# A change to a kernel

A Trainium2 kernel in raw Bass. Each change is traced through the code before it is run; then its result is given, and at the end why.

## The inputs

From the reference program:

~~~python
kernel_name = 'mk_cond_seq_d1_seqx_r2_8b4419'
_drawn_inputs = setup_inputs
def setup_inputs(seed: int=0):
    np.random.seed(seed)
    _w = jnp.asarray
    def _rec_inputs():
        import jax
        import jax.numpy as jnp
        _rk = jax.random.key(seed)
        x = -0.0003929 + 0.9999 * jax.random.normal(jax.random.fold_in(_rk, 1), (4, 1024, 512), jnp.float32)
        _lenS = 1024 - jax.random.randint(jax.random.fold_in(_rk, 7), (4,), 0, max(1, 1024 // 4) + 1, jnp.int32)
        _lenS2 = 1024 - jax.random.randint(jax.random.fold_in(_rk, 8), (4,), 0, max(1, 1024 // 4) + 1, jnp.int32)
        cond_256 = -0.0209273 + 1.04763 * jax.random.normal(jax.random.fold_in(_rk, 11), (4, 128), jnp.float32)
        return (x, cond_256)
    x, cond_256 = _rec_inputs()
    def _L0_cond_setup():
        import jax, jax.numpy as jnp
        import numpy as np
        EPS = 1e-06
        def act_quant(x):
            scale = 127.0 / jnp.clip(jnp.max(jnp.abs(x), axis=-1, keepdims=True), 1e-05, None)
            return jnp.clip(jnp.round(x * scale), -128.0, 127.0) / scale
        def weight_quant(w):
            scale = 1.0 / jnp.clip(jnp.mean(jnp.abs(w)), 1e-05, None)
            return jnp.clip(jnp.round(w * scale), -1.0, 1.0) / scale
        key = jax.random.key(seed)
        k0, k1, k2, k3, k4 = jax.random.split(key, 5)
        B, S, D, FF, C = (4, 2048, 512, 2048, 128)
        return {'x': jax.random.normal(k0, (B, S, D), jnp.float32), 'cond': jax.random.normal(k1, (B, C), jnp.float32), 'norm_w': jax.random.normal(k2, (D, C), jnp.float32) * 0.02, 'up_w': jax.random.normal(k3, (2 * FF, D), jnp.float32) * 0.02, 'down_w': jax.random.normal(k4, (D, FF), jnp.float32) * 0.02}
    _L0_cond_all = _L0_cond_setup()
    _L0_cond_in = {k: v for k, v in _L0_cond_all.items() if k in ('norm_w', 'up_w', 'down_w')}
    del _L0_cond_all
    return {'x': x, 'cond_256': cond_256, 'L0_cond_norm_w': _L0_cond_in['norm_w'], 'L0_cond_up_w': _L0_cond_in['up_w'], 'L0_cond_down_w': _L0_cond_in['down_w']}
def setup_inputs(seed=0):
    import zlib
    import numpy as np
    out = dict(_drawn_inputs(seed))
    spreads = {}
    factors = {}
    for name, (base, spread) in spreads.items():
        noise = np.random.default_rng([zlib.crc32(name.encode()), seed]).standard_normal(out[name].shape)
        drawn = base * np.exp(spread * noise) if base else spread * noise
        out[name] = jnp.asarray(drawn.astype(out[name].dtype))
    for name, factor in factors.items():
        out[name] = (out[name] * factor).astype(out[name].dtype)
    return out
~~~

## The kernel

This version passes the check below. Parts that the changes do not touch are left out, as marked.

~~~python
import math
from contextlib import ExitStack
import concourse.bass as bass
from concourse import mybir
P = 128
ALU = mybir.AluOpType
ACT = mybir.ActivationFunctionType
F32 = mybir.dt.float32
I32 = mybir.dt.int32
FP16 = mybir.dt.float16
BF16 = mybir.dt.bfloat16
AX = mybir.AxisListType
ROUND = 1.5 * 2.0 ** 23
EXPONENT = 0x7F800000
RSQRT_SEED = 0x5F3759DF
W_TOP = 2.0 ** 14
X_TOP = 2.0 ** 8
EPS = 1e-6
QMAX = 127.0
CLIP = 1e-5
OA22, OA11, OA12, OS1, OS2, OS3, OS4 = range(7)
XB11, XT1, XT2, XT3, XB21, XB22, XN4 = range(7)
NOP = 7
# ... lines 24 to 32 left out
):
    T, D = x_rows.shape
    NB, _, cols = x_cols.shape
    C, B = cond_t.shape
    J = up_t.shape[0]
    KT = D // P
    TB = T // NB
    HB = TB // 2
    TT = TB // P
    WJ = 2 * KT * P
    WO = NOP * 2 * P
    WA = 3 * 2 * P
    WS = 4 * 2 * P
    XO = NOP * 2 * HB
    PER_B = NB // B
    DC = WJ // D
    ND = J // DC
    NJ = NB * J
    LS = 4
    RS = 3
    NV = 3
    NG = 2
    assert C == P and TB == 512 and D == 512 and cols == KT * TB and J == 16 and WJ == DC * D and NB == 8
    x_rows = x_rows.rearrange("(b p i) d -> b p (i d)", p=P, i=TT)
    out = out.rearrange("(b p i) d -> b p (i d)", p=P, i=TT)
    Q_ORDER = [*range(2, J), 0, 1]
    Q_AT = {j: k for k, j in enumerate(Q_ORDER)}
    Q_FIRST = 3
    Q_COUNT = (2, 1, 1) * 4
    def h_home(b, j):
        return J + j if j < 2 and b % 2 == 1 else j
    with ExitStack() as ctx:
        def sb(name, shape, dt):
            return ctx.enter_context(nc.sbuf_tensor(name, shape, dt))
        def sem(name):
            return ctx.enter_context(nc.semaphore(name))
        lo_dram = nc.dram_tensor("w_lo_dram", [J, P, WO], FP16, kind="Internal").ap()
        w_hi = sb("w_hi", [P, J * WO], FP16)
        w_lo = sb("w_lo", [P, LS * WO], FP16)
        w_unscale = sb("w_unscale", [P, J], F32)
        dw = sb("dw", [P, J * D], BF16)
        sums = sb("sums", [P, 2 * WS], F32)
        xt = sb("xt", [P, KT, TB], F32)
        xs = sb("xs", [P, 2, D], F32)
        res = sb("res", [P, 2, D], F32)
        ta = sb("ta", [P, 2, HB], F32)
        tb = sb("tb", [P, 2, HB], F32)
        x_hi = sb("x_hi", [P, 2 * XO], FP16)
        x_lo = sb("x_lo", [P, 2 * XO], FP16)
        g = sb("g", [P, 3, TB], F32)
        p5 = sb("p5", [P, 2, HB], F32)
        h = sb("h", [P, (J + 2) * TB], F32)
        h_max = sb("h_max", [P, TB], F32)
        q = sb("q", [P, J * TB], BF16)
        raw = [q[:, k * 4 * TB:(k + 1) * 4 * TB].bitcast(F32) for k in range(RS)]
        junk = [q[:, 12 * TB + k * WJ:12 * TB + (k + 1) * WJ] for k in range(2)]
        down_raw = [sums[:, k * WJ:(k + 1) * WJ] for k in range(2)]
        xs_first = h[:, 8 * TB:12 * TB]
        zeros = h[:, 15 * TB:16 * TB].bitcast(BF16)[:, 0:TB]
        q_last = w_hi[:, 0:J * TB].bitcast(BF16)
        norm_sb = ta[:].rearrange("p a n -> p (a n)")
        res_late = [ta[:].rearrange("p a n -> p (a n)"), tb[:].rearrange("p a n -> p (a n)"),
                    *[xt[:, k, :] for k in range(KT)]]
        cond_sb = sb("cond_sb", [P, B], F32)
        cs_raw = sb("cs_raw", [P, KT * B], F32)
        cs = sb("cs", [P, KT * B], F32)
        cs_unscale = sb("cs_unscale", [P, 1], F32)
        peak = sb("peak", [P, 3], F32)
# ... lines 101 to 105 left out
        ms = sb("ms", [P, TT], F32)
        rs = sb("rs", [P, TT], F32)
        rs_t = sb("rs_t", [P, TT], F32)
        row_max = sb("row_max", [P, TT], F32)
        row_rec = sb("row_rec", [P, TT], F32)
        row_scale = sb("row_scale", [P, TT], F32)
        dequant = sb("dequant", [P, 2, TT], F32)
        d_sums = sb("d_sums", [P, ND], F32)
# ... lines 114 to 119 left out
        ps_v = ctx.enter_context(nc.psum_tensor("ps_v", [P, NV, TB], F32))
        ps_g = ctx.enter_context(nc.psum_tensor("ps_g", [P, NG, TB], F32))
        ps_y = ctx.enter_context(nc.psum_tensor("ps_y", [P, 2, TB], F32))
        ps_m = ctx.enter_context(nc.psum_tensor("ps_m", [P, TB], F32))
# ... lines 124 to 157 left out
        d_step = sem("d_step")
        d_scale_ready = sem("d_scale_ready")
        d_pass = sem("d_pass")
        dw_ready = sem("dw_ready")
        sumsq_first = sem("sumsq_first")
        sumsq_ready = sem("sumsq_ready")
        rs_step = sem("rs_step")
        rs_ready = sem("rs_ready")
        rs_rows = sem("rs_rows")
        xn_ready = sem("xn_ready")
        t_ready = sem("t_ready")
        x_hi_ready = sem("x_hi_ready")
        x_lo_ready = sem("x_lo_ready")
        pair_ready = sem("pair_ready")
        pair_copied = sem("pair_copied")
        u2_ready = sem("u2_ready")
        g_seeded = sem("g_seeded")
        u3_ready = sem("u3_ready")
        v2_ready = sem("v2_ready")
# ... lines 177 to 183 left out
        row_step = sem("row_step")
        scale_ready = sem("scale_ready")
        dequant_ready = sem("dequant_ready")
        scale_rows = sem("scale_rows")
        scaled_ready = sem("scaled_ready")
        q_ready = sem("q_ready")
        round_step = sem("round_step")
        q_act_ready = sem("q_act_ready")
        y_ready = sem("y_ready")
        y_done = sem("y_done")
        RS_STEPS = 11
        def spread_rs_at(c):
            return J // 2 + 1 if c == 1 else (c - 1) * J
        def rsqrt_at(c):
            return J // 2 if c == 1 else J if c == 2 else (c - 2) * J + 11
        def squares_at(c, i):
            return 3 + i if c == 1 else 12 + i if c == 2 else (c - 2) * J + 6 + i
        def xs_tile(c, i):
            return (c - 1) * TT + i
        def y_tile(c, i):
            return c * TT + i
        def operand(k):
            return {
                XB11: xt[:, 0:2, 0:HB],
                XT1: ta[:],
                XT2: tb[:],
                XT3: xt[:, 0:2, HB:TB],
                XB21: xt[:, 2:4, 0:HB],
                XB22: xt[:, 2:4, HB:TB],
                XN4: ta[:],
            }[k]
        block = ctx.enter_context(nc.Block())
        @block.sync
        def _(sp):
            def load_up(j):
                if j >= RS:
                    sp.wait_ge(wa_ready, j - RS + 1)
                    sp.wait_ge(s_step, 4 * (j - RS + 1))
                sp.dma_start(raw[j % RS], up_t[j]).then_inc(up_loaded[j % RS], 16)
            def store_lo(j):
                sp.wait_ge(ws_ready, j + 1)
                sp.dma_start(lo_dram[j], w_lo[:, (j % LS) * WO:(j % LS + 1) * WO]).then_inc(lo_stored[j % LS], 16)
            def load_lo(n):
                j = n % J
                sp.wait_ge(val_ready, n - LS + 1)
                sp.wait_ge(lo_stored[n % LS], 16 * (J // LS))
                sp.dma_start(w_lo[:, (n % LS) * WO:(n % LS + 1) * WO], lo_dram[j]).then_inc(lo_loaded[n % LS], 16)
            def load_xt(c):
                if c >= 1:
                    sp.wait_ge(x_lo_ready, NOP * c)
                sp.dma_start(xt[:].rearrange("p k n -> p (k n)"), x_cols[c]).then_inc(xt_loaded, 16)
            def load_xs(c, i):
                t = xs_tile(c, i)
                if t >= 2:
                    sp.wait_ge(sumsq_ready, t - 1)
                sp.dma_start(xs[:, t % 2, :], x_rows[c][:, i * D:(i + 1) * D]).then_inc(xs_loaded[t % 2], 16)
            def load_late(k):
                c, i = divmod(NB * TT - 6 + k, TT)
                sp.dma_start(res_late[k], x_rows[c][:, i * D:(i + 1) * D]).then_inc(late_loaded[k], 16)
            def store_late(k):
                u = NB * TT - 6 + k
                c, i = divmod(u, TT)
                sp.wait_ge(y_done, u + 1)
                sp.dma_start(out[c][:, i * D:(i + 1) * D], res_late[k]).then_inc(late_stored, 16)
            def load_res(c, i):
                u = y_tile(c, i)
                if u >= 2:
                    sp.wait_ge(y_stored[u % 2], 16 * (u // 2))
                sp.dma_start(res[:, u % 2, :], x_rows[c][:, i * D:(i + 1) * D]).then_inc(res_loaded[u % 2], 16)
            def store_y(c, i):
                u = y_tile(c, i)
                sp.wait_ge(y_done, u + 1)
                sp.dma_start(out[c][:, i * D:(i + 1) * D], res[:, u % 2, :]).then_inc(y_stored[u % 2], 16)
            def load_down_sum(k):
                if k < 2:
                    sp.wait_ge(ws_ready, J)
                else:
                    sp.wait_ge(d_summed, k - 1)
                sp.dma_start(down_raw[k % 2], down_t[:, k * WJ:(k + 1) * WJ]).then_inc(down_sum_loaded[k % 2], 16)
            def load_down(k):
                if k < 2:
                    sp.wait_ge(d_summed, ND - 1 + k)
                else:
                    sp.wait_ge(dw_ready, k - 1)
                sp.dma_start(down_raw[k % 2], down_t[:, k * WJ:(k + 1) * WJ]).then_inc(down_loaded[k % 2], 16)
# ... lines 269 to 277 left out
            for n in range(NJ):
# ... lines 279 to 291 left out
                if b == 1:
                    if j < 2:
                        load_down_sum(2 * j + 4)
                        load_down_sum(2 * j + 5)
                    if j == 2:
                        load_down(0)
                        load_down(1)
                    if 5 <= j < 5 + ND - 2:
                        load_down(j - 3)
                if j == 0 and 1 <= b < NB - 1:
                    load_xt(b + 1)
                for c in range(1, NB):
                    for i in range(TT):
                        if xs_tile(c, i) >= 2 and n == squares_at(c, i) - 1:
                            load_xs(c, i)
                if b >= 1 and j in (12, 13):
                    load_res(b - 1, j - 12)
                if b >= 2 and j < 4:
                    if j in (1, 2):
                        load_res(b - 2, j + 1)
                    store_y(b - 2, j)
                if b == NB - 1 and j in (4, 5, 6):
                    if j == 4:
                        sp.wait_ge(x_lo_ready, NOP * NB)
                    load_late(2 * (j - 4))
                    load_late(2 * (j - 4) + 1)
                if n + 3 >= J and n + 3 < NJ:
                    load_lo(n + 3)
            store_y(NB - 2, 0)
# ... lines 321 to 327 left out
        def _(pe):
            def product(n, op, xop, bank, half, start=False):
# ... lines 330 to 333 left out
                to = bank[:, half * HB:(half + 1) * HB]
                for kt in range(2):
                    wh = ((j * NOP + op) * 2 + kt) * P
                    wl = (((n % LS) * NOP + op) * 2 + kt) * P
                    xa = (((b % 2) * NOP + xop) * 2 + kt) * HB
                    hi, lo = x_hi[:, xa:xa + HB], x_lo[:, xa:xa + HB]
# ... lines 340 to 343 left out
            def first_pair(n):
                b, j = divmod(n, J)
                if b == 0:
                    pe.wait_ge(wa_ready, j + 1)
                else:
                    pe.wait_ge(lo_loaded[n % LS], 16 * ((n - J) // LS + 1))
                if n >= NV:
# ... lines 351 to 356 left out
            def second(n):
                pe.wait_ge(pair_copied, 2 * (n + 1))
                product(n, OS2, XT2, ps_v[:, n % NV, :], 0).then_inc(u2_ready, 1)
            def third(n):
                pe.wait_ge(g_seeded, n + 1)
                product(n, OS3, XT3, ps_v[:, n % NV, :], 0).then_inc(u3_ready, 1)
            def gates(n):
                bank = ps_g[:, n % NG, :]
                product(n, OA12, XB21, bank, 0)
                product(n, OS4, XB22, bank, 1).then_inc(gate_ready, 1)
            def fourth(n):
                pe.wait_ge(v2_ready, n + 1)
                product(n, OA22, XN4, ps_v[:, n % NV, :], 0).then_inc(val_ready, 1)
            def turn(k, column):
                return pe.transpose(ps_y[:, 1, k * P:(k + 1) * P], column.to_broadcast([P, P]), ident[:])
            def turn_peak(j):
                pe.wait_ge(w_clamped, j + 1)
                if j >= 1:
                    pe.wait_ge(w_step, 2 * j - 1)
                turn(j % 2, peak[:, j % 2:j % 2 + 1]).then_inc(w_rows, 1)
            def spread_rs(c):
                pe.wait_ge(rs_ready, c + 1)
                if c >= 1:
                    pe.wait_ge(xn_ready, c * KT)
                if c >= 3:
                    pe.wait_ge(scaled_ready, (c - 2) * J)
                for i in range(TT):
                    last = pe.transpose(ps_m[:, i * P:(i + 1) * P], rs[:, i:i + 1].to_broadcast([P, P]), ident[:])
                last.then_inc(rs_rows, 1)
            def turn_max(b):
                pe.wait_ge(h_max_ready, (b + 1) * J)
                pe.wait_ge(xn_ready, min(b + 3, NB) * KT)
                pe.wait_ge(scaled_ready, b * J)
                for i in range(TT):
                    last = pe.transpose(ps_m[:, i * P:(i + 1) * P], h_max[:, i * P:(i + 1) * P], ident[:])
                last.then_inc(max_rows, 1)
            def spread_scale(b):
                pe.wait_ge(scale_ready, b + 1)
                for i in range(TT):
                    last = pe.transpose(ps_m[:, i * P:(i + 1) * P], row_scale[:, i:i + 1].to_broadcast([P, P]), ident[:])
                last.then_inc(scale_rows, 1)
            def down(b, i):
                if i == 0:
                    pe.wait_ge(q_ready, (b + 1) * J)
                    if b == 0:
                        pe.wait_ge(dw_ready, ND)
                if y_tile(b, i) >= 2:
                    pe.wait_ge(y_done, y_tile(b, i) - 1)
                for j in range(J):
                    last = pe.matmul(ps_y[:, i % 2, :], q[:, j * TB + i * P:j * TB + (i + 1) * P],
                                     dw[:, j * D:(j + 1) * D], start=(j == 0), stop=(j == J - 1))
                last.then_inc(y_ready, 1)
            pe.wait_ge(consts_loaded, 32)
            for kt in range(KT):
                last = pe.matmul(ps_y[:, 0, kt * B:(kt + 1) * B], norm_sb[:, kt * P:(kt + 1) * P], cond_sb[:],
                                 start=True, stop=True)
            last.then_inc(cs_matmul, 1)
            pe.wait_ge(zeros_ready, 1)
            for k in range(NG):
                pe.matmul(ps_g[:, k, :], zeros[:, 0:P], zeros, start=True, stop=True)
            pe.wait_ge(ident_ready, 2)
            pe.wait_ge(cs_peak, 1)
            turn(2, peak[:, 2:3]).then_inc(cs_rows, 1)
            pe.wait_ge(cs_step, 2)
            turn_peak(0)
            spread_rs(0)
            turn_peak(1)
            for n in range(NJ + 1):
                b, j = divmod(n, J)
                if n < NJ:
                    first_pair(n)
                if n >= 1:
                    third(n - 1)
                    gates(n - 1)
                if b == 0 and j + 2 < J:
                    turn_peak(j + 2)
                if n < NJ:
                    second(n)
                if n >= 1:
                    fourth(n - 1)
                if n == NJ:
                    break
                if n == J + 4:
                    pe.wait_ge(d_sum_ready, 1)
                    turn(3, d_sum[:]).then_inc(d_rows, 1)
                if 1 <= b and j == 2:
                    spread_scale(b - 1)
                for c in range(1, NB):
                    if n == spread_rs_at(c):
                        spread_rs(c)
                if b >= 2 and j < 3:
                    down(b - 2, j + 1)
                if b >= 1 and j == J - 1:
                    down(b - 1, 0)
                if 1 <= b and j == 1:
                    turn_max(b - 1)
            down(NB - 2, 1)
            turn_max(NB - 1)
            down(NB - 2, 2)
            spread_scale(NB - 1)
            down(NB - 2, 3)
            banks = [ps_v[:, 0, :], ps_v[:, 1, :], ps_v[:, 2, :], ps_g[:, 0, :]]
            def last_down(j, i):
                return pe.matmul(banks[i], q_last[:, j * TB + i * P:j * TB + (i + 1) * P],
                                 dw[:, j * D:(j + 1) * D], start=(j == 0), stop=(j == J - 1))
            def quantized(j):
                if j % 2 == 0:
                    pe.wait_ge(q_ready, (NB - 1) * J + j // 2 + 1)
                else:
                    pe.wait_ge(q_act_ready, (j + 1) // 2)
            for j in range(J - 4):
# ... lines 468 to 477 left out
        def _(act):
            def copies(n):
                act.wait_ge(pair_ready, n + 1)
                if n >= NG:
                    act.wait_ge(g_ready, n - NG + 1)
                act.copy(ps_g[:, n % NG, 0:HB], ps_v[:, n % NV, 0:HB]).then_inc(pair_copied, 1)
                if n >= 2:
                    act.wait_ge(v2_ready, n - 1)
                act.copy(p5[:, n % 2, :], ps_v[:, n % NV, HB:TB]).then_inc(pair_copied, 1)
            def gelu(n):
                act.wait_ge(gate_ready, n + 1)
                if n < J:
                    act.wait_ge(w_unscaled, n + 1)
                if n >= 3:
                    act.wait_ge(h_max_ready, n - 2)
                act.activation(g[:, n % 3, :], ps_g[:, n % NG, :], ACT.Gelu,
                               scale=w_unscale[:, n % J:n % J + 1]).then_inc(g_ready, 1)
            def absolute(n):
                b, j = divmod(n, J)
                at = h_home(b, j) * TB
                act.wait_ge(h_ready, n + 1)
                act.activation(g[:, n % 3, :], h[:, at:at + TB], ACT.Abs).then_inc(h_abs_ready, 1)
            def square(c, i):
                if i == 0 and c >= 1:
                    act.wait_ge(rs_ready, c)
                if c == 0:
                    act.wait_ge(xs_first_loaded, 16)
                    tile, done = xs_first[:, i * D:(i + 1) * D], sumsq_first
                else:
                    t = xs_tile(c, i)
                    act.wait_ge(xs_loaded[t % 2], 16 * (t // 2 + 1))
                    tile, done = xs[:, t % 2, :], sumsq_ready
                act.activation(tile, tile, ACT.Square, accum_out=sumsq[:, i:i + 1]).then_inc(done, 1)
            def high(c, k):
                if k < 1:
                    act.wait_ge(xn_ready, c * KT + 2)
                elif k in (XB21, XB22):
                    act.wait_ge(xn_ready, c * KT + 4)
                else:
                    act.wait_ge(t_ready, c * 4 + {XT1: 1, XT2: 2, XT3: 3, XN4: 4}[k])
                if c >= 2:
                    act.wait_ge(val_ready, (c - 1) * J)
                at = ((c % 2) * NOP + k) * 2 * HB
                act.copy(x_hi[:, at:at + 2 * HB].rearrange("p (a n) -> p a n", a=2), operand(k)).then_inc(x_hi_ready, 1)
            def weight_bound(j):
                act.wait_ge(up_loaded[j % RS], (j // RS + 1) * 16)
                if j >= 2:
                    act.wait_ge(w_rows, j - 1)
                act.activation(junk[j % 2], raw[j % RS], ACT.Abs,
                               accum_out=peak[:, j % 2:j % 2 + 1]).then_inc(w_peak, 1)
            def weight_high(j):
                act.wait_ge(w_scaled, j + 1)
                act.activation(w_hi[:, j * WO:j * WO + WA], raw[j % RS][:, 2 * P:WJ], ACT.Copy,
                               scale=w_scale[:, j % 2:j % 2 + 1]).then_inc(wa_hi_ready, 1)
            def sum_down(k):
                act.wait_ge(down_sum_loaded[k % 2], (k // 2 + 1) * 16)
                if k >= 2:
                    act.wait_ge(d_summed, k - 1)
                act.activation(junk[k % 2], down_raw[k % 2], ACT.Abs,
                               accum_out=d_sums[:, k:k + 1]).then_inc(d_summed, 1)
# ... lines 538 to 592 left out
            for j in range(1, J, 2):
                at = h_home(NB - 1, j) * TB
                act.wait_ge(scaled_ready, (NB - 1) * J + j + 1)
                act.activation(h[:, at:at + TB], h[:, at:at + TB], ACT.Copy, bias=ROUND).then_inc(round_step, 1)
                act.wait_ge(round_step, (j + 1) // 2)
                act.activation(q_last[:, j * TB:(j + 1) * TB], h[:, at:at + TB], ACT.Copy,
                               bias=-ROUND).then_inc(q_act_ready, 1)
        @block.gpsimd
        def _(pool):
# ... lines 602 to 620 left out
            def weight_clamp(j):
                pool.wait_ge(w_peak, j + 1)
                at = peak[:, j % 2:j % 2 + 1]
                pool.tensor_scalar(at, at, 2.0 ** -100, 2.0 ** 110, ALU.max, ALU.min).then_inc(w_clamped, 1)
            def weight_unscale(j):
                pool.wait_ge(w_scaled, j + 1)
                if j == 0:
                    pool.wait_ge(cs_step, 5)
                pool.tensor_scalar(w_unscale[:, j:j + 1], p2[:, j % 2:j % 2 + 1], cs_unscale[:], None,
                                   ALU.mult).then_inc(w_unscaled, 1)
            def sums_high(j):
                pool.wait_ge(w_scaled, j + 1)
                pool.wait_ge(s_step, 4 * (j + 1))
                pool.tensor_scalar(w_hi[:, j * WO + WA:(j + 1) * WO], sums[:, (j % 2) * WS:(j % 2 + 1) * WS],
                                   w_scale[:, j % 2:j % 2 + 1], None, ALU.mult).then_inc(ws_hi_ready, 1)
            for j in range(J):
                sum_pair(j, 0)
# ... lines 638 to 642 left out
            for k in range(ND):
                part = down_raw[k % 2]
                pool.wait_ge(down_loaded[k % 2], (k // 2 + 1) * 16)
                pool.tensor_scalar(part, part, d_scale[:], ROUND, ALU.mult, ALU.add).then_inc(d_pass, 1)
                pool.wait_ge(d_pass, 2 * k + 1)
                pool.tensor_scalar(part, part, -ROUND, 1.0, ALU.add, ALU.mult).then_inc(d_pass, 1)
                pool.wait_ge(d_pass, 2 * k + 2)
                pool.tensor_scalar(dw[:, k * WJ:(k + 1) * WJ], part, 1.0, -1.0, ALU.min, ALU.max).then_inc(dw_ready, 1)
        @block.vector
        def _(dve):
            def power_of_two(slot, step, count, top, scale):
                a, p = peak_all[:, slot:slot + 1], p2[:, slot:slot + 1]
                dve.wait_ge(step, count)
                dve.tensor_scalar(p.bitcast(I32), a.bitcast(I32), EXPONENT, None, ALU.bitwise_and).then_inc(step, 1)
                dve.wait_ge(step, count + 1)
                return dve.tensor_scalar(scale.bitcast(I32), p.bitcast(I32), -1.0,
                                         float((254 << 23) + int(math.log2(top)) * (1 << 23)), ALU.mult, ALU.add)
            def weight_scale(j):
                slot = j % 2
                dve.wait_ge(w_rows, j + 1)
                dve.tensor_reduce(peak_all[:, slot:slot + 1], ps_y[:, 1, slot * P:(slot + 1) * P], AX.X,
                                  ALU.max).then_inc(w_step, 1)
                if j >= 2:
                    dve.wait_ge(w_unscaled, j - 1)
                    dve.wait_ge(wa_hi_ready, j - 1)
                    dve.wait_ge(ws_hi_ready, j - 1)
                power_of_two(slot, w_step, 2 * j + 1, W_TOP, w_scale[:, slot:slot + 1]).then_inc(w_scaled, 1)
            def weight_low_a(j):
                dve.wait_ge(w_scaled, j + 1)
                dve.wait_ge(wa_hi_ready, j + 1)
                if j >= LS:
                    dve.wait_ge(val_ready, j - LS + 1)
                    dve.wait_ge(lo_stored[j % LS], 16 * (j // LS))
                at = (j % LS) * WO
                dve.scalar_tensor_tensor(out=w_lo[:, at:at + WA], in0=raw[j % RS][:, 2 * P:WJ],
                                         scalar=w_scale[:, j % 2:j % 2 + 1], in1=w_hi[:, j * WO:j * WO + WA],
                                         op0=ALU.mult, op1=ALU.subtract).then_inc(wa_ready, 1)
            def weight_low_s(j):
                dve.wait_ge(ws_hi_ready, j + 1)
                at = (j % LS) * WO + WA
                dve.scalar_tensor_tensor(out=w_lo[:, at:at + WS], in0=sums[:, (j % 2) * WS:(j % 2 + 1) * WS],
                                         scalar=w_scale[:, j % 2:j % 2 + 1], in1=w_hi[:, j * WO + WA:(j + 1) * WO],
                                         op0=ALU.mult, op1=ALU.subtract).then_inc(ws_ready, 1)
            def rsqrt(c):
                base = c * RS_STEPS
                if c == 0:
                    dve.wait_ge(sumsq_first, TT)
                else:
                    dve.wait_ge(sumsq_ready, c * TT)
                if c >= 1:
                    dve.wait_ge(rs_rows, c)
                dve.tensor_scalar(ms[:], sumsq[:], 1.0 / D, EPS, ALU.mult, ALU.add).then_inc(rs_step, 1)
                dve.wait_ge(rs_step, base + 1)
                dve.tensor_scalar(rs_t[:].bitcast(I32), ms[:].bitcast(I32), 1, None,
                                  ALU.logical_shift_right).then_inc(rs_step, 1)
                dve.wait_ge(rs_step, base + 2)
                dve.tensor_scalar(rs[:].bitcast(I32), rs_t[:].bitcast(I32), -1.0, float(RSQRT_SEED),
                                  ALU.mult, ALU.add).then_inc(rs_step, 1)
                dve.wait_ge(rs_step, base + 3)
                for k in range(3):
                    dve.tensor_tensor(rs_t[:], rs[:], rs[:], ALU.mult).then_inc(rs_step, 1)
                    dve.wait_ge(rs_step, base + 3 * k + 4)
                    dve.scalar_tensor_tensor(out=rs_t[:], in0=rs_t[:], scalar=-0.5, in1=ms[:],
                                             op0=ALU.mult, op1=ALU.mult).then_inc(rs_step, 1)
                    dve.wait_ge(rs_step, base + 3 * k + 5)
                    last = dve.scalar_tensor_tensor(out=rs[:], in0=rs_t[:], scalar=1.5, in1=rs[:],
                                                    op0=ALU.add, op1=ALU.mult)
                    if k < 2:
                        last.then_inc(rs_step, 1)
                        dve.wait_ge(rs_step, base + 3 * k + 6)
                    else:
                        last.then_inc(rs_ready, 1)
            def norm(c, kt):
                dve.wait_ge(rs_rows, c + 1)
                dve.wait_ge(xt_loaded, (c + 1) * 16)
                at = kt * B + c // PER_B
                dve.scalar_tensor_tensor(out=xt[:, kt, :], in0=xt[:, kt, :], scalar=cs[:, at:at + 1], in1=ps_m[:],
                                         op0=ALU.mult, op1=ALU.mult).then_inc(xn_ready, 1)
            def difference(c, k):
                if k == XT1:
                    dve.wait_ge(xn_ready, c * KT + 2)
                    dve.tensor_tensor(ta[:], xt[:, 0:2, HB:TB], xt[:, 0:2, 0:HB], ALU.subtract).then_inc(t_ready, 1)
                elif k == XT2:
                    dve.wait_ge(xn_ready, c * KT + 4)
                    dve.wait_ge(t_ready, c * 4 + 1)
                    dve.tensor_tensor(tb[:], xt[:, 2:4, HB:TB], ta[:], ALU.subtract).then_inc(t_ready, 1)
                elif k == XT3:
                    dve.wait_ge(t_ready, c * 4 + 1)
                    dve.tensor_tensor(xt[:, 0:2, HB:TB], xt[:, 2:4, HB:TB], xt[:, 0:2, HB:TB],
                                      ALU.subtract).then_inc(t_ready, 1)
                else:
                    dve.wait_ge(t_ready, c * 4 + 2)
                    dve.wait_ge(x_lo_ready, c * NOP + XT1 + 1)
                    dve.tensor_tensor(ta[:], xt[:, 2:4, 0:HB], tb[:], ALU.subtract).then_inc(t_ready, 1)
            def low(c, k):
                at = ((c % 2) * NOP + k) * 2 * HB
                dve.wait_ge(x_hi_ready, c * NOP + k + 1)
                dve.tensor_tensor(x_lo[:, at:at + 2 * HB].rearrange("p (a n) -> p a n", a=2), operand(k),
                                  x_hi[:, at:at + 2 * HB].rearrange("p (a n) -> p a n", a=2),
                                  ALU.subtract).then_inc(x_lo_ready, 1)
            def seed_gate(n):
                dve.wait_ge(u2_ready, n + 1)
                dve.tensor_tensor(ps_g[:, n % NG, HB:TB], ps_v[:, n % NV, 0:HB], p5[:, n % 2, :],
                                  ALU.add).then_inc(g_seeded, 1)
            def second_val(n):
                dve.wait_ge(u3_ready, n + 1)
                dve.tensor_tensor(ps_v[:, n % NV, HB:TB], ps_v[:, n % NV, 0:HB], p5[:, n % 2, :],
                                  ALU.add).then_inc(v2_ready, 1)
            def hidden(n):
                b, j = divmod(n, J)
                at = h_home(b, j) * TB
                dve.wait_ge(val_ready, n + 1)
                dve.wait_ge(g_ready, n + 1)
                if b >= 1 and j >= 2:
                    dve.wait_ge(q_ready, (b - 1) * J + Q_AT[j] + 1)
                if b >= 2 and j < 2:
                    dve.wait_ge(q_ready, (b - 2) * J + Q_AT[j] + 1)
                dve.scalar_tensor_tensor(out=h[:, at:at + TB], in0=ps_v[:, n % NV, :],
                                         scalar=w_unscale[:, j:j + 1], in1=g[:, n % 3, :],
                                         op0=ALU.mult, op1=ALU.mult).then_inc(h_ready, 1)
            def peak_of(n):
                b, j = divmod(n, J)
                dve.wait_ge(h_abs_ready, n + 1)
                if j == 0:
                    if b >= 1:
                        dve.wait_ge(max_rows, b)
                    dve.tensor_copy(h_max[:], g[:, n % 3, :]).then_inc(h_max_ready, 1)
                else:
                    dve.wait_ge(h_max_ready, n)
                    dve.tensor_tensor(h_max[:], g[:, n % 3, :], h_max[:], ALU.max).then_inc(h_max_ready, 1)
            def row_scales(b):
                dve.wait_ge(max_rows, b + 1)
                dve.tensor_reduce(row_max[:], ps_m[:].rearrange("p (i n) -> p i n", i=TT), AX.X,
                                  ALU.max).then_inc(row_step, 1)
                dve.wait_ge(row_step, 3 * b + 1)
                dve.tensor_scalar(row_max[:], row_max[:], CLIP, None, ALU.max).then_inc(row_step, 1)
                dve.wait_ge(row_step, 3 * b + 2)
                dve.reciprocal(row_rec[:], row_max[:]).then_inc(row_step, 1)
                dve.wait_ge(row_step, 3 * b + 3)
                dve.tensor_scalar(row_scale[:], row_rec[:], QMAX, None, ALU.mult).then_inc(scale_ready, 1)
            def row_dequant(b):
                if b == 0:
                    dve.wait_ge(d_step, 5)
                dve.tensor_scalar(dequant[:, b % 2, :], row_max[:], 1.0 / QMAX, d_mean[:], ALU.mult,
                                  ALU.mult).then_inc(dequant_ready, 1)
            def scaled(b, j):
                at = h_home(b, j) * TB
                dve.wait_ge(scale_rows, b + 1)
                dve.tensor_tensor(h[:, at:at + TB], h[:, at:at + TB], ps_m[:], ALU.mult).then_inc(scaled_ready, 1)
            def rounded(b, j, to):
                at = h_home(b, j) * TB
                dve.wait_ge(scaled_ready, b * J + (Q_AT[j] if b < NB - 1 else j) + 1)
                if 1 <= b < NB - 1:
                    dve.wait_ge(y_ready, b * TT)
                dve.tensor_scalar(to[:, j * TB:(j + 1) * TB], h[:, at:at + TB], ROUND, ROUND, ALU.add,
                                  ALU.subtract).then_inc(q_ready, 1)
            def residual(b, i, bank):
                u = y_tile(b, i)
# ... lines 801 to 803 left out
                if late >= 0:
                    dve.wait_ge(late_loaded[late], 16)
                    tile = res_late[late]
                else:
                    dve.wait_ge(res_loaded[u % 2], 16 * (u // 2 + 1))
                    tile = res[:, u % 2, :]
                dve.scalar_tensor_tensor(out=tile, in0=bank, scalar=dequant[:, b % 2, i:i + 1],
                                         in1=tile, op0=ALU.mult, op1=ALU.add).then_inc(y_done, 1)
            dve.wait_ge(cs_matmul, 1)
            dve.tensor_scalar(cs_raw[:], ps_y[:, 0, 0:KT * B], 1.0, None, ALU.add).then_inc(cs_step, 1)
            dve.wait_ge(cs_step, 1)
            dve.tensor_reduce(peak[:, 2:3], cs_raw[:], AX.X, ALU.max, apply_absolute_value=True).then_inc(cs_peak, 1)
# ... lines 816 to 818 left out
            dve.tensor_scalar(peak_all[:, 2:3], peak_all[:, 2:3], 2.0 ** -100, 2.0 ** 110, ALU.max,
                              ALU.min).then_inc(cs_step, 1)
            power_of_two(2, cs_step, 3, X_TOP, cs_scale[:]).then_inc(cs_scaled, 1)
            dve.tensor_scalar(cs_unscale[:], p2[:, 2:3], 1.0 / (W_TOP * X_TOP), None, ALU.mult).then_inc(cs_step, 1)
            dve.wait_ge(cs_scaled, 1)
            dve.tensor_scalar(cs[:], cs_raw[:], cs_scale[:], None, ALU.mult).then_inc(cs_scaled, 1)
            for i in range(2, TT):
                tile = xs_first[:, i * D:(i + 1) * D]
# ... lines 827 to 851 left out
            for n in range(NJ + 2):
                b, j = divmod(n, J)
                if 1 <= b < NB and j == 2:
                    row_scales(b - 1)
                if n >= 2:
                    hidden(n - 2)
                if 1 <= n < NJ + 1:
                    second_val(n - 1)
                if n >= 2:
                    peak_of(n - 2)
                if b >= 2 and j < 4 and n < NJ:
                    residual(b - 2, j, ps_y[:, j % 2, :])
                k = j - Q_FIRST
                tiles = []
                if 1 <= b < NB and 0 <= k < len(Q_COUNT):
                    tiles = Q_ORDER[sum(Q_COUNT[:k]):sum(Q_COUNT[:k + 1])]
                for t in tiles:
                    scaled(b - 1, t)
                if b == 0 and j + 2 < J:
                    weight_scale(j + 2)
                if n < NJ:
                    seed_gate(n)
                if n == 0:
                    low(0, XN4)
                for t in tiles:
                    rounded(b - 1, t, q)
                if b == 0:
                    if j + 2 < J:
                        weight_low_a(j + 2)
                        weight_low_s(j + 2)
# ... lines 882 to 898 left out
                    if j == 15:
                        low(1, XB21)
                        low(1, XB22)
                        low(1, XN4)
                if b == 1 and j == 3:
                    dve.wait_ge(d_summed, ND)
                    dve.tensor_reduce(d_sum[:], d_sums[:], AX.X, ALU.add).then_inc(d_sum_ready, 1)
                if b == 1 and j == 4:
# ... lines 907 to 914 left out
                    dve.scalar_tensor_tensor(out=d_total[:], in0=d_one[:], scalar=float(P), in1=d_total[:],
                                             op0=ALU.mult, op1=ALU.add).then_inc(d_step, 1)
                    dve.wait_ge(d_step, 4)
                    dve.tensor_scalar(d_mean[:], d_total[:], 1.0 / (J * P * D), CLIP, ALU.mult,
# ... lines 919 to 955 left out
def kernel(x, cond_256, L0_cond_norm_w, L0_cond_up_w, L0_cond_down_w):
# ... lines 957 to 963 left out
    FF = down.shape[1]
    TB, KT, J = 512, D // 128, FF // 128
# ... lines 966 to 976 left out
    for name, a in laid.items():
        a = _np.ascontiguousarray(a)
        arrays[f"in_{name}_dram"] = a
        args.append(nc.dram_tensor(f"in_{name}_dram", a.shape, _mybir.dt.from_np(a.dtype), kind="ExternalInput").ap())
    args.append(nc.dram_tensor("out_0_dram", rows.shape, _mybir.dt.float32, kind="ExternalOutput").ap())
# ... lines 982 to 985 left out
~~~

## The check

Each version is built for the chip and then run in the instruction-level simulator with its race detector on. The run must end, and the outputs must be finite and agree with the reference within bounds. A version can fail by a data race, a semaphore race, a deadlock, NaN or inf, wrong values, a read of memory that it has not written, or a refusal by the build. The simulator fills memory that was never written with NaN and refuses most reads of bytes that still belong to an earlier tile.

## Change 1, to the kernel above

~~~diff
--- before.py
+++ after.py
@@ -58,7 +58,7 @@
     Q_ORDER = [*range(2, J), 0, 1]
     Q_AT = {j: k for k, j in enumerate(Q_ORDER)}
     Q_FIRST = 3
-    Q_COUNT = (2, 1, 1) * 4
+    Q_COUNT = (1, 2, 1) * 4
     def h_home(b, j):
         return J + j if j < 2 and b % 2 == 1 else j
     with ExitStack() as ctx:
@@ -67,6 +67,8 @@
         def sem(name):
             return ctx.enter_context(nc.semaphore(name))
         lo_dram = nc.dram_tensor("w_lo_dram", [J, P, WO], FP16, kind="Internal").ap()
+        rs_dram = nc.dram_tensor("rs_dram", [NB, T // NB], F32, kind="Internal").ap()
+        scale_dram = nc.dram_tensor("scale_dram", [NB, T // NB], F32, kind="Internal").ap()
         w_hi = sb("w_hi", [P, J * WO], FP16)
         w_lo = sb("w_lo", [P, LS * WO], FP16)
         w_unscale = sb("w_unscale", [P, J], F32)
@@ -79,6 +81,7 @@
         tb = sb("tb", [P, 2, HB], F32)
         x_hi = sb("x_hi", [P, 2 * XO], FP16)
         x_lo = sb("x_lo", [P, 2 * XO], FP16)
+        by_row = sb("by_row", [P, TB], F32)
         g = sb("g", [P, 3, TB], F32)
         p5 = sb("p5", [P, 2, HB], F32)
         h = sb("h", [P, (J + 2) * TB], F32)
@@ -164,6 +167,10 @@
         rs_step = sem("rs_step")
         rs_ready = sem("rs_ready")
         rs_rows = sem("rs_rows")
+        rs_stored = sem("rs_stored")
+        rs_loaded = sem("rs_loaded")
+        scale_stored = sem("scale_stored")
+        scale_loaded = sem("scale_loaded")
         xn_ready = sem("xn_ready")
         t_ready = sem("t_ready")
         x_hi_ready = sem("x_hi_ready")
@@ -192,12 +199,10 @@
         y_ready = sem("y_ready")
         y_done = sem("y_done")
         RS_STEPS = 11
-        def spread_rs_at(c):
-            return J // 2 + 1 if c == 1 else (c - 1) * J
         def rsqrt_at(c):
-            return J // 2 if c == 1 else J if c == 2 else (c - 2) * J + 11
+            return J // 2 - 1 if c == 1 else 12 if c == 2 else (c - 2) * J + 11
         def squares_at(c, i):
-            return 3 + i if c == 1 else 12 + i if c == 2 else (c - 2) * J + 6 + i
+            return 3 + i if c == 1 else 8 + i if c == 2 else (c - 2) * J + 6 + i
         def xs_tile(c, i):
             return (c - 1) * TT + i
         def y_tile(c, i):
@@ -245,6 +250,23 @@
                 c, i = divmod(u, TT)
                 sp.wait_ge(y_done, u + 1)
                 sp.dma_start(out[c][:, i * D:(i + 1) * D], res_late[k]).then_inc(late_stored, 16)
+            def spread_rs(c):
+                sp.wait_ge(rs_ready, c + 1)
+                sp.dma_start(rs_dram[c].rearrange("(p i) -> p i", p=P), rs[:]).then_inc(rs_stored, 16)
+            def load_rs(c):
+                sp.wait_ge(rs_stored, 16 * c)
+                sp.wait_ge(xn_ready, c * KT)
+                if c >= 3:
+                    sp.wait_ge(scaled_ready, (c - 2) * J)
+                sp.dma_start(by_row[:], rs_dram[c:c + 1].to_broadcast([P, TB])).then_inc(rs_loaded, 16)
+            def spread_scale(b):
+                sp.wait_ge(scale_ready, b + 1)
+                sp.dma_start(scale_dram[b].rearrange("(p i) -> p i", p=P), row_scale[:]).then_inc(scale_stored, 16)
+                sp.wait_ge(scale_stored, 16 * (b + 1))
+                sp.wait_ge(xn_ready, min(b + 3, NB) * KT)
+                if b >= 1:
+                    sp.wait_ge(scaled_ready, b * J)
+                sp.dma_start(by_row[:], scale_dram[b:b + 1].to_broadcast([P, TB])).then_inc(scale_loaded, 16)
             def load_res(c, i):
                 u = y_tile(c, i)
                 if u >= 2:
@@ -298,8 +320,15 @@
                         load_down(1)
                     if 5 <= j < 5 + ND - 2:
                         load_down(j - 3)
+                if b >= 1 and j == 2:
+                    spread_scale(b - 1)
                 if j == 0 and 1 <= b < NB - 1:
                     load_xt(b + 1)
+                for c in range(1, NB):
+                    if n == rsqrt_at(c):
+                        spread_rs(c)
+                    if n == (rsqrt_at(c) if c < 3 else (c - 1) * J - 1):
+                        load_rs(c)
                 for c in range(1, NB):
                     for i in range(TT):
                         if xs_tile(c, i) >= 2 and n == squares_at(c, i) - 1:
@@ -374,24 +403,22 @@
                 if j >= 1:
                     pe.wait_ge(w_step, 2 * j - 1)
                 turn(j % 2, peak[:, j % 2:j % 2 + 1]).then_inc(w_rows, 1)
-            def spread_rs(c):
-                pe.wait_ge(rs_ready, c + 1)
-                if c >= 1:
-                    pe.wait_ge(xn_ready, c * KT)
-                if c >= 3:
-                    pe.wait_ge(scaled_ready, (c - 2) * J)
+            def spread_rs_first():
+                pe.wait_ge(rs_ready, 1)
                 for i in range(TT):
                     last = pe.transpose(ps_m[:, i * P:(i + 1) * P], rs[:, i:i + 1].to_broadcast([P, P]), ident[:])
                 last.then_inc(rs_rows, 1)
             def turn_max(b):
                 pe.wait_ge(h_max_ready, (b + 1) * J)
-                pe.wait_ge(xn_ready, min(b + 3, NB) * KT)
-                pe.wait_ge(scaled_ready, b * J)
+                if b == 0:
+                    pe.wait_ge(xn_ready, KT)
+                else:
+                    pe.wait_ge(scale_ready, b)
                 for i in range(TT):
                     last = pe.transpose(ps_m[:, i * P:(i + 1) * P], h_max[:, i * P:(i + 1) * P], ident[:])
                 last.then_inc(max_rows, 1)
-            def spread_scale(b):
-                pe.wait_ge(scale_ready, b + 1)
+            def spread_scale_last():
+                pe.wait_ge(scale_ready, NB)
                 for i in range(TT):
                     last = pe.transpose(ps_m[:, i * P:(i + 1) * P], row_scale[:, i:i + 1].to_broadcast([P, P]), ident[:])
                 last.then_inc(scale_rows, 1)
@@ -419,7 +446,7 @@
             turn(2, peak[:, 2:3]).then_inc(cs_rows, 1)
             pe.wait_ge(cs_step, 2)
             turn_peak(0)
-            spread_rs(0)
+            spread_rs_first()
             turn_peak(1)
             for n in range(NJ + 1):
                 b, j = divmod(n, J)
@@ -439,11 +466,6 @@
                 if n == J + 4:
                     pe.wait_ge(d_sum_ready, 1)
                     turn(3, d_sum[:]).then_inc(d_rows, 1)
-                if 1 <= b and j == 2:
-                    spread_scale(b - 1)
-                for c in range(1, NB):
-                    if n == spread_rs_at(c):
-                        spread_rs(c)
                 if b >= 2 and j < 3:
                     down(b - 2, j + 1)
                 if b >= 1 and j == J - 1:
@@ -453,7 +475,7 @@
             down(NB - 2, 1)
             turn_max(NB - 1)
             down(NB - 2, 2)
-            spread_scale(NB - 1)
+            spread_scale_last()
             down(NB - 2, 3)
             banks = [ps_v[:, 0, :], ps_v[:, 1, :], ps_v[:, 2, :], ps_g[:, 0, :]]
             def last_down(j, i):
@@ -689,8 +711,10 @@
                     dve.wait_ge(sumsq_first, TT)
                 else:
                     dve.wait_ge(sumsq_ready, c * TT)
-                if c >= 1:
-                    dve.wait_ge(rs_rows, c)
+                if c == 1:
+                    dve.wait_ge(rs_rows, 1)
+                elif c >= 2:
+                    dve.wait_ge(rs_stored, 16 * (c - 1))
                 dve.tensor_scalar(ms[:], sumsq[:], 1.0 / D, EPS, ALU.mult, ALU.add).then_inc(rs_step, 1)
                 dve.wait_ge(rs_step, base + 1)
                 dve.tensor_scalar(rs_t[:].bitcast(I32), ms[:].bitcast(I32), 1, None,
@@ -713,11 +737,18 @@
                     else:
                         last.then_inc(rs_ready, 1)
             def norm(c, kt):
-                dve.wait_ge(rs_rows, c + 1)
                 dve.wait_ge(xt_loaded, (c + 1) * 16)
                 at = kt * B + c // PER_B
-                dve.scalar_tensor_tensor(out=xt[:, kt, :], in0=xt[:, kt, :], scalar=cs[:, at:at + 1], in1=ps_m[:],
-                                         op0=ALU.mult, op1=ALU.mult).then_inc(xn_ready, 1)
+                if c == 0:
+                    dve.wait_ge(rs_rows, 1)
+                    dve.scalar_tensor_tensor(out=xt[:, kt, :], in0=xt[:, kt, :], scalar=cs[:, at:at + 1], in1=ps_m[:],
+                                             op0=ALU.mult, op1=ALU.mult).then_inc(xn_ready, 1)
+                else:
+                    dve.wait_ge(rs_loaded, c * 16)
+                    tile = xt[:, kt, :].rearrange("q (i p) -> q i p", i=TT)
+                    dve.scalar_tensor_tensor(out=tile, in0=tile, scalar=cs[:, at:at + 1],
+                                             in1=by_row[:].rearrange("q (p i) -> q i p", i=TT),
+                                             op0=ALU.mult, op1=ALU.mult).then_inc(xn_ready, 1)
             def difference(c, k):
                 if k == XT1:
                     dve.wait_ge(xn_ready, c * KT + 2)
@@ -779,6 +810,8 @@
                 dve.wait_ge(row_step, 3 * b + 2)
                 dve.reciprocal(row_rec[:], row_max[:]).then_inc(row_step, 1)
                 dve.wait_ge(row_step, 3 * b + 3)
+                if b >= 1:
+                    dve.wait_ge(scale_stored, 16 * b)
                 dve.tensor_scalar(row_scale[:], row_rec[:], QMAX, None, ALU.mult).then_inc(scale_ready, 1)
             def row_dequant(b):
                 if b == 0:
@@ -787,8 +820,14 @@
                                   ALU.mult).then_inc(dequant_ready, 1)
             def scaled(b, j):
                 at = h_home(b, j) * TB
-                dve.wait_ge(scale_rows, b + 1)
-                dve.tensor_tensor(h[:, at:at + TB], h[:, at:at + TB], ps_m[:], ALU.mult).then_inc(scaled_ready, 1)
+                if b == NB - 1:
+                    dve.wait_ge(scale_rows, 1)
+                    dve.tensor_tensor(h[:, at:at + TB], h[:, at:at + TB], ps_m[:], ALU.mult).then_inc(scaled_ready, 1)
+                else:
+                    dve.wait_ge(scale_loaded, 16 * (b + 1))
+                    tile = h[:, at:at + TB].rearrange("q (i p) -> q i p", i=TT)
+                    dve.tensor_tensor(tile, tile, by_row[:].rearrange("q (p i) -> q i p", i=TT),
+                                      ALU.mult).then_inc(scaled_ready, 1)
             def rounded(b, j, to):
                 at = h_home(b, j) * TB
                 dve.wait_ge(scaled_ready, b * J + (Q_AT[j] if b < NB - 1 else j) + 1)
@@ -865,11 +904,13 @@
                 tiles = []
                 if 1 <= b < NB and 0 <= k < len(Q_COUNT):
                     tiles = Q_ORDER[sum(Q_COUNT[:k]):sum(Q_COUNT[:k + 1])]
+                if k == 0 and 1 <= b < NB:
+                    seed_gate(n)
                 for t in tiles:
                     scaled(b - 1, t)
                 if b == 0 and j + 2 < J:
                     weight_scale(j + 2)
-                if n < NJ:
+                if n < NJ and not (k == 0 and b >= 1):
                     seed_gate(n)
                 if n == 0:
                     low(0, XN4)
~~~

### Trace

**Step 1. The hunks in order.**
- `Q_COUNT` (2,1,1)*4 becomes (1,2,1)*4: the batching of `scaled`/`rounded`.
- New DRAM `rs_dram` and `scale_dram`, each [8,512] F32.
- New SBUF `by_row` [128,512] F32, 2048 bytes per partition.
- New semaphores `rs_stored`, `rs_loaded`, `scale_stored`, `scale_loaded`.
- `spread_rs_at` goes. `rsqrt_at`: c=1 8→7, c=2 16→12. `squares_at`: c=2 12+i→8+i.
- Sync gains `spread_rs`, `load_rs`, `spread_scale` and their calls.
- PE keeps `spread_rs_first` and `spread_scale_last`. `turn_max` has new waits. Two per-block calls on PE go.
- DVE: `rsqrt`, `norm`, `row_scales` and `scaled` change waits and operands. `seed_gate` moves ahead at k=0, b>=1.

**Step 2. `Q_COUNT`.** The running totals are 1,3,4,5,7,8,9,11,12,13,15,16, which reach 16. In iteration j, `hidden` takes tile j-2 and needs `Q_AT[j-2]+1 = j-3` rounds, all issued earlier on DVE. At j=4 it needs 1 and has 1. At j=5 it needs 2 and has 3. At j=7 it needs 4 and has 5. At j=10 it needs 7 and has 9. At j=15 it needs 12 and has 16. Could the slower first batch starve `hidden`? No. No total exceeds the old one (2,3,4,6,...), so the `raw` and `junk` bytes in `q` are not overwritten any sooner.

**Step 3. Space.** Bytes per partition: w_hi 57344, w_lo 14336, w_unscale 64, dw 16384, sums 8192, xt 8192, xs 4096, res 4096, ta+tb 4096, x_hi+x_lo 28672, by_row 2048, g 6144, p5 2048, h 36864, h_max 2048, q 16384. The sum is 211008. The limit is about 208 KiB, leaving about 1,800. The printed small tensors are 16+64+64+4+12+6*16+32+32 = 320. Declarations at 101 to 105 and 114 to 119 are left out. The names used (peak_all, p2, w_scale, cs_scale, sumsq, the d_ scalars and an fp32 `ident` of 512) suggest about 600. Rounding each small one to 32 bytes gives roughly 1300 in all, which is still under about 1,800. It is tight, but no overflow follows.

**Step 4. Data layout.** `rs_dram[c]` as "(p i) -> p i" puts rs[p,i] at p*4+i. The broadcast gives by_row[q, p*4+i] = rs[p,i]. The old transpose gave ps_m[q, i*128+p] = rs[p,i]. `norm` now pairs xt viewed "(i p) -> q i p" with by_row viewed "(p i) -> q i p", so column i*128+p meets rs[p,i]. `scaled` does the same with h. The values agree. All operands start at partition 0, and later dimensions step inside a row, so the quadrant rule is kept. The DMA source repeats its rows with step 0; the Trainium skill allows a source to repeat, only a destination must not.

**Step 5. DRAM read after write.** `load_rs(c)` waits `rs_stored, 16 * c`. Stores start at c=1, so c stores have been issued: 16 for c=1, 48 for c=3, 112 for c=7. Can two stores fill one count together? Store 2 at n=12 follows the wait for 16 at n=7. Store 4 at n=43 follows the wait at n=31. One is in flight at a time. `scale_stored` is waited at 16*(b+1) right after its store. These are full counts, as DMA completion demands.

**Step 6. `rs` and `row_scale` overwritten.** `rsqrt(1)` waits `rs_rows, 1` for the PE reader. `rsqrt(2)` waits rs_stored 16, and `rsqrt(7)` waits 96, the sixth store. `row_scales(b)` waits `scale_stored, 16 * b` before writing row_scale: 16 for b=1, 112 for b=7, and stores 0 to 6 make 112. The only PE read now is the last one, behind `scale_ready, NB`.

**Step 7. `by_row` reuse.** Order of loads: rs1 (n=7), rs2 (n=12), scale0 (n=18), rs3 (n=31), scale1 (n=34), ..., rs7 (n=95), scale5 (n=98), scale6 (n=114).
- rs2 waits xn_ready 8, so norm(1) has read.
- scale0 waits xn_ready 12, so norm(2) has read.
- rs3 waits scaled_ready 16, so scaled(0) has read.
- scale1 waits xn_ready 16.
- rs7 waits scaled_ready 80, so scaled(4) has read.
- scale6 waits scaled_ready 96 and xn_ready 32.

`rs_loaded` and `scale_loaded` never have two loads in flight, because each next load waits on readers of the former. Readers wait c*16 and 16*(b+1), which match.

**Step 8. `ps_m`.** Most of the removed PE waits protected readers that have moved to by_row. The remaining readers are norm(0), row_scales and scaled(7). turn_max(0) waits xn_ready 4. turn_max(b) waits `scale_ready, b`, whose increment follows the reduce through row_step. The last spread waits scale_ready 8. scaled(7) waits scale_rows 1, incremented once. No PE write meets a DVE read in the bank.

**Step 9. Deadlock around n=16b+2.** Sync waits scale_ready b from row_scales(b-1), first in DVE iteration 16b+2. That needs turn_max at PE 16b+1 and weights through 16b+1; load_lo has been issued through 16b+4. It also waits for norm(b+1). The old turn_max demanded the same xn count before row_scales, so those norms precede it on DVE. Their inputs, load_rs(b+1) at 16b-1 (12 for c=2) and load_xt at 16b, are already issued. residual(b-2,3) at j=3 needs load_res issued after spread_scale, which does not depend on that residual. At n=18 load_down(1) waits d_summed 8 ahead of spread_scale(0), while scaled(0) waits behind it at DVE 19. ACT's call for sum_down(7) is left out. Its loads are issued at n=17, and what ACT needs from DVE through iteration 19, such as hidden(17), seed_gate(18) and second_val(17), stands before that scaled.

**Step 10. Block 0 timing.** Squares for c=1 are at ACT 3 to 6, and rsqrt(1) at DVE 7. square(2,0) at ACT 8 waits rs_ready 2. Does DVE 7 need ACT 8? Visible needs include copies(7) and weight_high(9); where ACT places the latter is left out, but the pattern j+2 in iteration j puts it at 7. xs loads for c=2 fall at sync 7 to 10, and rsqrt(2) at 12 needs sumsq_ready 8 from ACT 11. At sync 12 load_rs(2) waits xn_ready 8. The placement of norm(1) is left out, yet low(1,XB21) at j=15 needs it. Uploads and stores in the left-out lines stand before the new calls in the loop body, so no cycle shows.

**Step 11. `seed_gate` move.** At b>=1, j=3 it runs before scaled, and the second call is excluded by `not (k == 0 and b >= 1)`. Its u2_ready needs PE second(n), which needs copies(n) and first_pair(n), none behind scaled of that iteration. Exactly one seed is issued per n.

**Step 12. Weighing.** No fault was found. The riskiest access is the shared by_row, rewritten by alternating DMAs; waits such as `sp.wait_ge(xn_ready, min(b + 3, NB) * KT)` and `sp.wait_ge(scaled_ready, (c - 2) * J)` close it. Leftover risks are the SBUF margin and a cycle in block 0 through unseen placements. The forecast is a pass.

Verdict before the run: it passes the check (chance of passing: 83 in 100).

### Result

The version passed the check. It also gave the right result on a Trainium2 chip.

## Why change 1 passed

A near version deadlocked:

~~~text
DeadlockException: Deadlock detected!
simulate(): machine quiescent with 22 timeline(s) still parked — deadlock:
  Core 0: DVE waits for an instruction of its own.
  Core 0: DVE is stuck at I-10169 (TensorScalarPtr, kernel.py:791): q_ready (Sem187) is 0 and must b
~~~

From that version to this one:

~~~diff
--- before.py
+++ after.py
@@ -58,6 +58,6 @@
     Q_ORDER = [*range(2, J), 0, 1]
     Q_AT = {j: k for k, j in enumerate(Q_ORDER)}
-    Q_FIRST = 4
-    Q_COUNT = (2, 1) * 5 + (1,)
+    Q_FIRST = 3
+    Q_COUNT = (1, 2, 1) * 4
     def h_home(b, j):
         return J + j if j < 2 and b % 2 == 1 else j
@@ -905,9 +905,11 @@
                 if 1 <= b < NB and 0 <= k < len(Q_COUNT):
                     tiles = Q_ORDER[sum(Q_COUNT[:k]):sum(Q_COUNT[:k + 1])]
+                if k == 0 and 1 <= b < NB:
+                    seed_gate(n)
                 for t in tiles:
                     scaled(b - 1, t)
                 if b == 0 and j + 2 < J:
                     weight_scale(j + 2)
-                if n < NJ:
+                if n < NJ and not (k == 0 and b >= 1):
                     seed_gate(n)
                 if n == 0:
~~~

The easiest break is the in-order DVE loop. In each iteration `hidden(n - 2)` runs before that iteration's `rounded`. From block 1 on, for tiles 2 and up, `hidden` waits `dve.wait_ge(q_ready, (b - 1) * J + Q_AT[j] + 1)`. At b=1, j=4 it handles tile 2, so it needs `q_ready` at 1, and only an earlier DVE iteration can supply that.

`Q_FIRST = 3` with `Q_COUNT = (1, 2, 1) * 4` rounds one tile at j=3. The totals before j=4 to 8 are 1, 3, 4, 5, 7 against needs of 1 to 5. Before j=15 all 16 are done against a need of 12.

The near version has `Q_FIRST = 4`. Nothing is rounded before j=4, and `hidden` stands ahead of that first batch. The message agrees: DVE "waits for an instruction of its own" at a TensorScalarPtr, with `q_ready` at 0. Its required value is cut off; the code gives 1. The instruction is the `scalar_tensor_tensor` in `hidden`: it stands at line 760 of the first kernel, and the hunks above it shift it by 31 lines to 791.

The deciding rule comes from the code: a wait on an engine's own later instruction never ends. The moved `seed_gate` increments `g_seeded`, not `q_ready`, so it does not cure that wait. The new `by_row` loads hold by their waits on `xn_ready` and `scaled_ready`.

The trace in hindsight. Step 2 decided the matter: it compares the need `j-3` with the tiles rounded earlier, and its counts at j=4, 5, 7, 10 and 15 recount correctly. Steps 5 to 8 close the reuse of `rs`, `row_scale`, `by_row` and `ps_m` with the right counts. Step 3's printed sum of 211008 is right, but its small-tensor total rested on left-out declarations; the build settles that it fits. Steps 9 and 10 rested partly on left-out placements: ACT's `sum_down(7)`, `weight_high(9)`, `norm(1)`, and the uploads and stores on the sync queue. The simulator pass settles that no deadlock arises there, and the chip run gave right results.

To carry over. When a change shifts the start or batch sizes of work on an in-order engine, tabulate per iteration what earlier iterations have produced against what that engine's own waits need. Check the first iteration above all, where the wait may stand ahead of the batch.
